# A change to a kernel

A Trainium2 kernel in Tile for eight cores. Each change is traced through the code before it is run; then its result is given, and at the end why.

## The inputs

From the reference program:

~~~python
kernel_name = 'mk_flamingo_gated_d1_seqx_r2_639a69'
~~~

The reference program's inputs, by name, type and shape, before any split over the cores:

~~~text
x: bfloat16 [2, 1024, 2048]
ctx_4096: bfloat16 [2, 2048, 2048]
g_xattn: bfloat16 [1]
g_ffn: bfloat16 [1]
L0_xattn_x1_scale: bfloat16 [1]
L0_xattn_x1_zp: bfloat16 [1]
L0_xattn_x2_scale: bfloat16 [1]
L0_xattn_x2_zp: bfloat16 [1]
L0_ffn_weight: bfloat16 [2048, 2048]
~~~

## The kernel

This version passes the check below.

~~~python
import concourse.bass as bass
import concourse.tile as tile
from concourse import mybir
from concourse.libnrt import (
    PhysicalAddress,
    get_dma_mask_from_physical,
    logical_to_physical_core_id,
)
from concourse.masks import make_identity
BF = mybir.dt.bfloat16
FH = mybir.dt.float16
F32 = mybir.dt.float32
U16 = mybir.dt.uint16
ALU = mybir.AluOpType
ACTF = mybir.ActivationFunctionType
ET = mybir.EngineType
AX = mybir.AxisListType
GROUPS = [list(range(8))]
P = 128
D = 2048
KT = D // P
NB = 4
NW = D // NB
EPS = 1e-5
MAGIC = 1024.0
KB = 1024
def input_shard_spec():
    return {
        "x": ("core_a", ("core_b", "hbm"), None),
        "ctx_4096": ("core_a", "hbm", None),
    }
def kernel(tc, ins, outs):
    nc = tc.nc
    x_d = ins["x"][0]
    ctx_d = ins["ctx_4096"][0]
    w_d = ins["L0_ffn_weight"]
    out_rows = outs[0][:, :, :].rearrange("b s d -> (b s) d").rearrange(
        "(r m p) d -> p r m d", r=8, m=2
    )
    with (
        tc.tile_pool(name="cst", bufs=1) as cst,
        tc.tile_pool(name="q2p", bufs=1) as q2p,
        tc.tile_pool(name="twp", bufs=1) as twp,
        tc.tile_pool(name="wk", bufs=1) as wk,
        tc.tile_pool(name="sm", bufs=1) as sm,
        tc.tile_pool(name="ps", bufs=1, space=bass.MemoryType.PSUM) as ps,
    ):
        q2 = [
            [q2p.tile([P, D], FH, name=f"q2_{s}_{j}", offset=4 * KB * (s * 8 + j)) for j in range(8)]
            for s in range(2)
        ]
        wr = [twp.tile([P, D], BF, name=f"w{m}", offset=4 * m * KB) for m in range(2)]
        wg = [
            [twp.tile([P, D], BF, name=f"wg{m}{t}", offset=(8 + 8 * m + 4 * t) * KB) for t in range(2)]
            for m in range(2)
        ]
        q1 = [twp.tile([P, D], FH, name=f"q1_{m}", offset=(24 + 4 * m) * KB) for m in range(2)]
        tw_b = twp.tile([P, 8, D], FH, name="tw_b", offset=32 * KB)
        tw_t = wk.tile([P, D], FH, name="tw_t")
        xt = [wk.tile([P, D], BF, name=f"x{m}") for m in range(2)]
        x2 = [wk.tile([P, D], F32, name=f"x2_{m}") for m in range(2)]
        x1 = [wk.tile([P, D], BF, name=f"x1_{m}") for m in range(2)]
        q1T = [wk.tile([P, D], FH, name=f"q1T{m}", tag=f"qT{m}") for m in range(2)]
        tw_s = wk.tile([P, 512], U16, name="tw_s")
        tw_r = wk.tile([P, 8, 512], U16, name="tw_r")
        wev = sm.tile([1, 8, 2], F32, name="wev")
        scal = sm.tile([P, 6], BF, name="scal")
        def bank(i, dt=F32, w=NW, name="bk"):
            return ps.tile([P, w], dt, name=name, tag=f"b{i}", bufs=1)
        def small(name, w=1):
            return sm.tile([P, w], F32, name=name)
        names = [
            "L0_xattn_x1_scale",
            "L0_xattn_x1_zp",
            "L0_xattn_x2_scale",
            "L0_xattn_x2_zp",
            "g_xattn",
            "g_ffn",
        ]
        with tc.manual_schedule(engines={ET.PE, ET.DVE, ET.Activation, ET.Pool}):
            def load_x(m, parts, engs):
                w = D // parts
                for h in range(parts):
                    c = slice(h * w, (h + 1) * w)
                    engs[h % len(engs)].dma_start(out=xt[m][:, c], in_=x_d[m * P : (m + 1) * P, c])
            def load_ctx(j, eng=nc.sync):
                eng.dma_start(
                    out=q2[0][j][:].bitcast(BF), in_=ctx_d[j * P : (j + 1) * P, :]
                )
            def load_scalar(i, eng):
                eng.dma_start(out=scal[:, i : i + 1], in_=ins[names[i]][:].partition_broadcast(P))
            cin = [tw_r[:], wev[:], tw_b[:]]
            for j in range(8):
                cin.append(q2[1][j][:])
            cctx = tc.collective(replica_groups=GROUPS, shared_outs=cin, sems=12)
            cc = cctx.__enter__()
            for h in range(4):
                c = slice(h * 512, (h + 1) * 512)
                (nc.scalar if h == 1 else nc.sync).dma_start(out=xt[0][:, c], in_=x_d[0:P, c])
            for i in (2, 3):
                load_scalar(i, nc.scalar)
            for i in (0, 1):
                load_scalar(i, nc.gpsimd)
            nc.scalar.preload_act_table(ACTF.Tanh)
            load_ctx(0)
            load_ctx(1)
            nc.sync.dma_start(out=xt[1][:], in_=x_d[P : 2 * P, :])
            load_ctx(2)
            apid = nc.scalar.partition_id()
            wv0 = w_d[0:1024, :].rearrange("(i r j) d -> r j i d", i=4, r=8)
            wv1 = w_d[1024:2048, :].rearrange("(i r j) d -> r j i d", i=2, r=8)
            def load_w(m):
                src = (wv0, wv1)[m][bass.ds(apid, 1), :, :, :].rearrange("r j i d -> (r j) i d")
                nc.scalar.dma_start(out=wr[m][:], in_=src)
            zero = cst.tile([P, NW], BF, name="zero")
            nc.vector.memset(zero[:], 0.0)
            idh = cst.tile([P, P], FH, name="idh")
            make_identity(nc, idh[:])
            mhalf = cst.tile([P, 1], F32, name="mhalf")
            nc.gpsimd.memset(mhalf[:], -0.5)
            noff = cst.tile([P, 1], F32, name="noff")
            nc.gpsimd.memset(noff[:], -(MAGIC + 128.0))
            ones = cst.tile([P, P], F32, name="ones")
            nc.gpsimd.memset(ones[:], 1.0)
            for i in range(4, 6):
                load_scalar(i, nc.gpsimd)
            ppid = nc.tensor.partition_id()
            qoff = [((ppid + s) % 2) * 1024 for s in range(2)]
            def warm_up(n):
                warm = bank(7, name="warm")
                for _ in range(n):
                    nc.tensor.matmul(warm[:], lhsT=zero[:, 0:P], rhs=zero[:], start=True, stop=True)
            warm_up(20)
            lst = [sm.tile([P, 4, 6], F32, name=f"st{m}") for m in range(2)]
            def ln_stats(m, rng):
                for i in rng:
                    nc.vector.bn_stats(lst[m][:, i, :], xt[m][:, i * 512 : (i + 1) * 512])
            def ln_aggr(m):
                mv = small(f"mv{m}", 2)
                nc.vector.bn_aggr(mv[:], lst[m][:].rearrange("p a b -> p (a b)"))
                return mv
            def rstd_of(mv, tag):
                v = small(f"v{tag}")
                nc.vector.tensor_scalar(v[:], mv[:, 1:2], EPS, None, ALU.add)
                r = small(f"rs{tag}")
                nc.gpsimd.tensor_tensor(r[:], v[:], mhalf[:], ALU.pow)
                return r
            ln_stats(0, range(4))
            mv0 = ln_aggr(0)
            rs0 = rstd_of(mv0, "a0")
            sf = small("sf", 6)
            nc.vector.tensor_copy(sf[:, 0:4], scal[:, 0:4])
            s1, z1, s2, z2 = (sf[:, i : i + 1] for i in range(4))
            r12 = small("r12", 4)
            nc.vector.reciprocal(r12[:], sf[:, 0:4])
            r1, r2 = r12[:, 0:1], r12[:, 2:3]
            zb = small("zb", 4)
            nc.vector.tensor_scalar(zb[:], sf[:, 0:4], MAGIC, None, ALU.add)
            zb1, zb2 = zb[:, 1:2], zb[:, 3:4]
            nzb1 = small("nzb1")
            nc.vector.tensor_scalar(nzb1[:], zb1, -1.0, None, ALU.mult)
            c12 = small("c12")
            ncz = small("ncz")
            nc.vector.tensor_mul(c12[:], s1, s2)
            def ln_quant(m, mv, r):
                a = small(f"a{m}")
                nc.vector.tensor_mul(a[:], r[:], r1)
                nb = small(f"nb{m}")
                nc.vector.scalar_tensor_tensor(
                    nb[:], mv[:, 0:1], a[:], zb1, ALU.mult, ALU.subtract
                )
                nc.vector.tensor_scalar(q1[m][:], xt[m][:], a[:], nb[:], ALU.mult, ALU.subtract)
                nc.vector.tensor_scalar(
                    q1[m][:], q1[m][:], MAGIC, MAGIC + 255.0, ALU.max, ALU.min
                )
            def q1_tp(m, b):
                t = bank(4 + b, FH, 512, name=f"tq{m}{b}")
                def one(jj):
                    sl, j = divmod(b * 4 + jj, 8)
                    nc.tensor.transpose(
                        t[:, jj * P : (jj + 1) * P],
                        q1[m][:, bass.ds(qoff[sl] + j * P, P)],
                        idh[:],
                    )
                return [lambda jj=jj: one(jj) for jj in range(4)], t
            def q1_evac(m, b, t, act):
                d = q1T[m][:, b * 512 : (b + 1) * 512]
                if act:
                    nc.scalar.activation(d, t[:], ACTF.Identity, bias=nzb1[:])
                else:
                    nc.vector.tensor_scalar(d, t[:], nzb1[:], None, ALU.add)
            s1sum = small("s1sum", 2)
            def row_sum(m):
                nc.scalar.activation(
                    x1[0][:], q1[m][:], ACTF.Identity, bias=nzb1[:], accum_out=s1sum[:, m : m + 1]
                )
            HALF = (slice(0, 1024), slice(1024, 2048))
            ALL = slice(0, D)
            def passA(j, c=ALL):
                nc.scalar.activation(
                    q2[0][j][:, c], q2[0][j][:, c].bitcast(BF), ACTF.Identity, bias=zb2, scale=r2
                )
            def clip(j, c=ALL):
                nc.vector.tensor_scalar(
                    q2[0][j][:, c], q2[0][j][:, c], MAGIC, MAGIC + 255.0, ALU.max, ALU.min
                )
            acc1 = [[None] * NB for _ in range(2)]
            def mm1(m, n, s, j):
                kk = s * 8 + j
                first = acc1[m][n] is None
                if first:
                    acc1[m][n] = [bank(m * 4 + n, name=f"acc{m}{n}"), 0]
                a = acc1[m][n]
                a[1] += 1
                nc.tensor.matmul(
                    a[0][:],
                    lhsT=q1T[m][:, kk * P : (kk + 1) * P],
                    rhs=q2[s][j][:, n * NW : (n + 1) * NW],
                    start=first,
                    stop=(a[1] == KT),
                )
            def mm_tile(m, ns, s, j):
                for n in ns:
                    mm1(m, n, s, j)
            ALLN = (0, 1, 2, 3)
            def send(j):
                for arm in tc.SwitchCoreId([ET.Pool], n=256):
                    rank = arm.logical % 8
                    mine = logical_to_physical_core_id(arm.logical, arm.node_id_4)
                    ph = logical_to_physical_core_id(
                        arm.logical - rank + (rank ^ 1), arm.node_id_4
                    )
                    pa = PhysicalAddress.from_phys(ph, node_id=arm.node_id_4)
                    cc.remote_dma(
                        q2[1][j][:],
                        q2[0][j][:],
                        remote_sem=cc.sems[j],
                        pid=pa.pnc,
                        routing_id=pa.rid,
                        dma_engine_mask=get_dma_mask_from_physical(mine, ph),
                        local_sem=cc.sems[10],
                    )
                cc.wait_inc(cc.sems[j], 16, acquire=[q2[1][j][:]])
            def passA_dve(j, c=ALL):
                nc.vector.tensor_scalar(
                    q2[0][j][:, c], q2[0][j][:, c].bitcast(BF), r2, zb2, ALU.mult, ALU.add
                )
            def passA_pool(j, c=ALL):
                nc.gpsimd.tensor_scalar(
                    q2[0][j][:, c], q2[0][j][:, c].bitcast(BF), r2, zb2, ALU.mult, ALU.add
                )
            N01 = (0, 1)
            order1 = [(0, 0), (0, 1), (0, 2), (1, 0), (1, 1), (1, 2), (0, 3), (0, 4)]
            order1 += [(0, 5), (1, 3), (1, 4), (0, 6), (1, 5), (0, 7), (1, 6), (1, 7)]
            done1 = [0, 0]
            def m0_tiles(n):
                for _ in range(n):
                    mm_tile(0, ALLN, *order1[done1[0]])
                    done1[0] += 1
            def m1_tiles(n):
                for _ in range(n):
                    mm_tile(1, N01, *order1[done1[1]])
                    done1[1] += 1
            def weave(tp, m, ns):
                i = 0
                for f in tp:
                    f()
                    mm1(m, ns[i], *order1[done1[m]])
                    i = (i + 1) % len(ns)
                    done1[m] += i == 0
            passA(0)
            for h in HALF:
                passA_pool(1, h)
            ln_quant(0, mv0, rs0)
            clip(0)
            send(0)
            tps, tts = zip(*[q1_tp(0, b) for b in range(4)])
            for f in tps[0] + tps[1] + tps[2]:
                f()
            q1_evac(0, 0, tts[0], True)
            clip(1, HALF[0])
            q1_evac(0, 1, tts[1], False)
            ln_stats(1, (0,))
            clip(1, HALF[1])
            send(1)
            q1_evac(0, 2, tts[2], True)
            ln_stats(1, (1, 2))
            m0_tiles(1)
            passA(2, HALF[0])
            passA_pool(2, HALF[1])
            weave(tps[3], 0, ALLN)
            clip(2, HALF[0])
            clip(2, HALF[1])
            q1_evac(0, 3, tts[3], True)
            send(2)
            for j in (3, 4, 5):
                load_ctx(j, nc.gpsimd)
            ln_stats(1, (3,))
            mv1 = ln_aggr(1)
            rs1 = rstd_of(mv1, "a1")
            row_sum(0)
            load_w(0)
            ln_quant(1, mv1, rs1)
            m0_tiles(4)
            tps, tts = zip(*[q1_tp(1, b) for b in range(4)])
            for b in range(4):
                if b < 2:
                    for f in tps[b]:
                        f()
                else:
                    weave(tps[b], 1, N01)
                q1_evac(1, b, tts[b], b % 2 == 0)
            load_w(1)
            passA_dve(3)
            clip(3)
            send(3)
            load_ctx(6, nc.gpsimd)
            passA_dve(4)
            clip(4)
            send(4)
            load_ctx(7, nc.gpsimd)
            wsum = small("wsum", 2)
            nc.scalar.activation(x1[0][:], wr[0][:], ACTF.Abs, accum_out=wsum[:, 0:1])
            row_sum(1)
            nc.scalar.activation(x1[0][:], wr[1][:], ACTF.Abs, accum_out=wsum[:, 1:2])
            m1_tiles(2)
            m0_tiles(1)
            m1_tiles(1)
            m0_tiles(1)
            m1_tiles(1)
            id4 = idh[:].rearrange("p (j i) -> p j i", i=4)
            id2 = idh[:].rearrange("p (j i) -> p i j", i=2)
            pm = [cst.tile([P, 32], BF, name=f"pm{i}") for i in range(2)]
            em = [cst.tile([P, P], BF, name=f"em{i}") for i in range(2)]
            pf = cst.tile([P, 32], F32, name="pf")
            nc.gpsimd.tensor_scalar(
                em[0][:].rearrange("p (i j) -> p i j", i=2), id2, 2.0, 0.0, ALU.mult, ALU.add
            )
            nc.gpsimd.tensor_scalar(
                em[1][:].rearrange("p (i j) -> p i j", i=2), id2, -2.0, 0.0, ALU.mult, ALU.add
            )
            nc.vector.tensor_copy(pf[:], id4[:, :, 0])
            for i in range(1, 4):
                nc.vector.scalar_tensor_tensor(
                    pf[:], id4[:, :, i], float(4**i), pf[:], ALU.mult, ALU.add
                )
            for i, f in enumerate((1.0, 3.0)):
                nc.vector.tensor_scalar(pm[i][:], pf[:], f, None, ALU.mult)
            passA_dve(5)
            clip(5)
            send(5)
            ws_ps = bank(7, name="wsps")
            nc.tensor.matmul(ws_ps[0:1, 0:2], lhsT=ones[:, 0:1], rhs=wsum[:], start=True, stop=True)
            wl = sm.tile([1, 2], F32, name="wl")
            nc.scalar.copy(wl[:], ws_ps[0:1, 0:2])
            winc = cc.remote_dma_broadcast_einops(
                wev[:], wl[:], remote_sem=cc.sems[8], repeat="R p f -> S p R f"
            )
            cc.wait_inc(cc.sems[8], winc, acquire=[wev[:]])
            passA_dve(6)
            clip(6)
            send(6)
            tg = small("tg", 2)
            nc.vector.tensor_copy(sf[:, 4:6], scal[:, 4:6])
            nc.scalar.activation(tg[:], sf[:, 4:6], ACTF.Tanh)
            nc.vector.tensor_mul(c12[:], c12[:], tg[:, 0:1])
            nc.vector.scalar_tensor_tensor(ncz[:], c12[:], -1.0, zb2, ALU.mult, ALU.mult)
            xb = small("xb", 2)
            nc.vector.tensor_scalar(xb[:], s1sum[:], ncz[:], None, ALU.mult)
            passA_dve(7)
            clip(7)
            send(7)
            for m in range(2):
                nc.scalar.activation(
                    x2[m][:], xt[m][:], ACTF.Identity, bias=xb[:, m : m + 1]
                )
            m0_tiles(1)
            m1_tiles(1)
            m0_tiles(2)
            cmean = small("cmean")
            thr = small("thr", 2)
            wb_ps = bank(7, name="wbps")
            nc.tensor.matmul(
                wb_ps[:, 0:16],
                lhsT=ones[0:1, :],
                rhs=wev[:].rearrange("p a b -> p (a b)"),
                start=True,
                stop=True,
            )
            nc.vector.reduce_sum(cmean[:], wb_ps[:, 0:16], axis=AX.X)
            nc.vector.tensor_scalar(
                cmean[:], cmean[:], 1.0 / float(D * D), 1e-5, ALU.mult, ALU.max
            )
            nc.vector.tensor_scalar(thr[:, 0:1], cmean[:], 0.5, None, ALU.mult)
            nc.vector.tensor_scalar(thr[:, 1:2], cmean[:], -0.5, None, ALU.mult)
            for m in range(2):
                nc.vector.tensor_scalar(wg[m][0][:], wr[m][:], thr[:, 0:1], None, ALU.is_gt)
                nc.vector.tensor_scalar(wg[m][1][:], wr[m][:], thr[:, 1:2], None, ALU.is_lt)
            m0_tiles(3)
            m1_tiles(1)
            wp_ps = bank(6, name="wpps")
            for k in range(KT):
                for t in range(2):
                    nc.tensor.matmul(
                        wp_ps[:, k * 32 : (k + 1) * 32],
                        lhsT=wg[0][t][:, k * P : (k + 1) * P],
                        rhs=pm[t][:],
                        start=(t == 0),
                        stop=(t == 1),
                    )
            nc.scalar.copy(tw_s[:], wp_ps[:])
            tinc = cc.remote_dma_broadcast_einops(
                tw_r[:], tw_s[:], remote_sem=cc.sems[9], repeat="R p f -> S p R f"
            )
            cc.wait_inc(cc.sems[9], tinc, acquire=[tw_r[:]])
            for q in range(4):
                wt_ps = bank((7, 6)[q % 2], name=f"wtps{q % 2}")
                for k4 in range(4):
                    k = q * 4 + k4
                    for t in range(2):
                        nc.tensor.matmul(
                            wt_ps[:, k4 * P : (k4 + 1) * P],
                            lhsT=wg[1][t][:, k * P : (k + 1) * P],
                            rhs=em[t][:],
                            start=(t == 0),
                            stop=(t == 1),
                        )
                nc.scalar.copy(tw_t[:, q * 512 : (q + 1) * 512], wt_ps[:])
                if q < 2:
                    m0_tiles(1 if q == 0 else KT - done1[0])
                else:
                    m1_tiles(1)
            binc = cc.remote_dma_broadcast_einops(
                tw_b[:], tw_t[:], remote_sem=cc.sems[11], repeat="R p f -> S p R f"
            )
            cc.wait_inc(cc.sems[11], binc, acquire=[tw_b[:]])
            cc.wait_inc(
                cc.sems[10],
                128,
                acquire_for_writing=[q2[0][j][:] for j in range(8)],
                block_collective=True,
            )
            m1_tiles(KT - done1[1])
            cctx.__exit__(None, None, None)
            ssum = [small(f"ssum{m}", 8) for m in range(2)]
            nmu = [small(f"nmu{m}") for m in range(2)]
            for m, mv in enumerate((mv0, mv1)):
                nc.vector.tensor_scalar(nmu[m][:], mv[:, 0:1], -1.0, None, ALU.mult)
            sq = [wk.tile([P, NW], BF, name=f"sq{i}") for i in range(2)]
            mf = [wk.tile([P, 1024], BF, name=f"mf{i}") for i in range(2)]
            MOPS = (ALU.max, ALU.min)
            def evac1(m, n):
                c = slice(n * NW, (n + 1) * NW)
                nc.vector.scalar_tensor_tensor(
                    x1[m][:, c], acc1[m][n][0][:], c12[:], x2[m][:, c], ALU.mult, ALU.add,
                    accum_out=ssum[m][:, n : n + 1],
                )
                nc.scalar.activation(
                    sq[n % 2][:], x1[m][:, c], ACTF.Square, bias=nmu[m][:],
                    accum_out=ssum[m][:, 4 + n : 5 + n],
                )
                if n % 2 == 1:
                    for i, op in enumerate(MOPS):
                        h = slice((n // 2) * 512, (n // 2 + 1) * 512)
                        nc.vector.tensor_tensor(
                            mf[i][:, h], x1[m][:, (n - 1) * NW : n * NW], x1[m][:, c], op
                        )
            coef = [None, None]
            def ln2(m):
                mx = small(f"mx{m}", 2)
                for i, op in enumerate(MOPS):
                    f = mf[i]
                    nc.vector.tensor_tensor(f[:, 0:512], f[:, 0:512], f[:, 512:1024], op)
                for i, op in enumerate(MOPS):
                    f = mf[i]
                    nc.vector.tensor_tensor(f[:, 0:256], f[:, 0:256], f[:, 256:512], op)
                mv = small(f"mv2{m}", 2)
                mm = small(f"mm2{m}", 2)
                nc.vector.tensor_reduce(
                    mm[:], ssum[m][:].rearrange("p (a b) -> p a b", a=2), axis=AX.X, op=ALU.add
                )
                nc.vector.tensor_reduce(mx[:, 0:1], mf[0][:, 0:256], axis=AX.X, op=MOPS[0])
                nc.vector.tensor_scalar(mv[:], mm[:], 1.0 / D, None, ALU.mult)
                nc.vector.tensor_reduce(mx[:, 1:2], mf[1][:, 0:256], axis=AX.X, op=MOPS[1])
                dm = small(f"dm{m}")
                nc.vector.tensor_add(dm[:], mv[:, 0:1], nmu[m][:])
                nv = small(f"nv{m}")
                nc.vector.scalar_tensor_tensor(
                    nv[:], dm[:], dm[:], mv[:, 1:2], ALU.mult, ALU.subtract
                )
                v = small(f"vb{m}")
                nc.vector.tensor_scalar(v[:], nv[:], -1.0, EPS, ALU.mult, ALU.add)
                r = small(f"rsb{m}")
                nc.gpsimd.tensor_tensor(r[:], v[:], mhalf[:], ALU.pow)
                d = small(f"d{m}", 2)
                nc.vector.tensor_scalar(d[:], mx[:], mv[:, 0:1], None, ALU.subtract)
                am = small(f"am{m}")
                nc.vector.scalar_tensor_tensor(
                    am[:], d[:, 1:2], -1.0, d[:, 0:1], ALU.mult, ALU.max
                )
                nc.vector.tensor_scalar(am[:], am[:], r[:], 1e-5, ALU.mult, ALU.max)
                s = small(f"s2{m}")
                nc.vector.reciprocal(s[:], am[:])
                a = small(f"a2{m}")
                nc.vector.tensor_scalar(a[:], s[:], r[:], 127.0, ALU.mult, ALU.mult)
                b = small(f"b2{m}")
                nc.vector.tensor_scalar(b[:], mv[:, 0:1], a[:], -(MAGIC + 128.0), ALU.mult, ALU.add)
                q = wk.tile([P, D], FH, name=f"qa{m}")
                for h in range(2):
                    c = slice(h * 1024, (h + 1) * 1024)
                    nc.vector.tensor_scalar(q[:, c], x1[m][:, c], a[:], b[:], ALU.mult, ALU.subtract)
                    nc.vector.tensor_scalar(
                        q[:, c], q[:, c], MAGIC, MAGIC + 255.0, ALU.max, ALU.min
                    )
                coef[m] = small(f"cf{m}")
                nc.vector.tensor_scalar(
                    coef[m][:], am[:], cmean[:], 0.5 / 127.0, ALU.mult, ALU.mult
                )
                nc.vector.tensor_mul(coef[m][:], coef[m][:], tg[:, 1:2])
                return q
            aT = [None, None]
            def aT_transpose(m, q, banks):
                aT[m] = wk.tile([P, D], FH, name=f"aT{m}", tag=f"qT{m}")
                for b in range(4):
                    t = bank(banks[b], FH, 512, name=f"ta{m}{b}")
                    for jj in range(4):
                        kk = b * 4 + jj
                        nc.tensor.transpose(
                            t[:, jj * P : (jj + 1) * P], q[:, kk * P : (kk + 1) * P], idh[:]
                        )
                    d = aT[m][:, b * 512 : (b + 1) * 512]
                    if b % 2 == 0:
                        nc.scalar.activation(d, t[:], ACTF.Identity, bias=noff[:])
                    else:
                        nc.vector.tensor_scalar(d, t[:], noff[:], None, ALU.add)
            twf = [None] * NB
            def convert(n):
                twf[n] = twp.tile([P, KT, NW], FH, name=f"twf{n}", offset=16 * KB * n)
                for h in range(2):
                    i = 2 * n + h
                    o = twf[n][:, :, h * 256 : (h + 1) * 256].bitcast(U16).rearrange(
                        "p k (r j) -> p r k j", r=8
                    )
                    nc.vector.tensor_scalar(
                        o,
                        tw_r[:].rearrange("p r (k j) -> p r k j", j=32),
                        14 - 2 * i,
                        0xC000,
                        ALU.logical_shift_left,
                        ALU.bitwise_and,
                    )
            def tw_rhs(n, k, lo, hi):
                if n < 2:
                    return twf[n][:, k, lo:hi]
                c = k * P + (n - 2) * 64
                return tw_b[:, lo // 64 : hi // 64, c : c + 64]
            ots = {}
            def stage2(m, n, lo, hi, b):
                acc = bank(b, name=f"acc2_{b}")
                for k in range(KT):
                    nc.tensor.matmul(
                        acc[:, 0 : hi - lo],
                        lhsT=aT[m][:, k * P : (k + 1) * P],
                        rhs=tw_rhs(n, k, lo, hi),
                        start=(k == 0),
                        stop=(k == KT - 1),
                    )
                o = wk.tile([P, hi - lo], BF, name=f"o{m}{n}{lo}")
                c = slice(n * NW + lo, n * NW + hi)
                nc.vector.scalar_tensor_tensor(
                    o[:], acc[:, 0 : hi - lo], coef[m][:], x1[m][:, c], ALU.mult, ALU.add
                )
                ots[(m, n, lo)] = o
            for n in range(NB):
                evac1(0, n)
            convert(0)
            qa0 = ln2(0)
            for n in (2, 3):
                for i in range(KT):
                    mm1(1, n, *order1[i])
                    if n == 3 and i == 13:
                        aT_transpose(0, qa0, (0, 1, 2, 3))
            convert(1)
            evac1(1, 0)
            evac1(1, 1)
            evac1(1, 2)
            evac1(1, 3)
            stage2(0, 0, 0, NW, 2)
            qa1 = ln2(1)
            stage2(0, 1, 0, NW, 3)
            stage2(0, 2, 0, NW, 0)
            stage2(0, 3, 0, NW, 1)
            aT_transpose(1, qa1, (4, 5, 6, 7))
            stage2(1, 0, 0, NW, 2)
            stage2(1, 1, 0, NW, 3)
            stage2(1, 2, 0, 256, 6)
            stage2(1, 2, 256, NW, 1)
            stage2(1, 3, 0, 256, 7)
            stage2(1, 3, 256, 384, 0)
            stage2(1, 3, 384, NW, 2)
        order = [(0, n, 0, NW) for n in range(4)] + [(1, n, 0, NW) for n in range(2)]
        order += [(1, 2, 0, 256), (1, 2, 256, 512), (1, 3, 0, 256), (1, 3, 256, 384), (1, 3, 384, 512)]
        pid = nc.sync.partition_id()
        land = []
        off = 0
        for i, (m, n, lo, hi) in enumerate(order):
            land.append(q2p.tile([P, 8, hi - lo], BF, name=f"land{i}", offset=off))
            off += 16 * (hi - lo)
        with tc.collective(
            replica_groups=GROUPS, shared_outs=[L[:] for L in land], sems=len(order)
        ) as cc:
            for i, (m, n, lo, hi) in enumerate(order):
                L = land[i]
                o = ots[(m, n, lo)]
                for arm in tc.SwitchCoreId([ET.Pool], n=256):
                    rank = arm.logical % 8
                    base = arm.logical - rank
                    phys = [logical_to_physical_core_id(base + r, arm.node_id_4) for r in range(8)]
                    masks = [get_dma_mask_from_physical(phys[r], phys[0]) for r in range(8)]
                    if rank == 0:
                        if i == 0:
                            cc.wait_entry_barrier(synchronizes=[L[:]])
                        cc.wait_inc(
                            cc.sems[i],
                            sum(bin(masks[r]).count("1") for r in range(1, 8)),
                            acquire=[L[:]],
                        )
                    else:
                        pa = PhysicalAddress.from_phys(phys[0], node_id=arm.node_id_4)
                        cc.remote_dma(
                            L[:, rank, :],
                            o[:],
                            remote_sem=cc.sems[i],
                            pid=pa.pnc,
                            routing_id=pa.rid,
                            dma_engine_mask=masks[rank],
                        )
                cs = slice(n * NW + lo, n * NW + hi)
                nc.sync.dma_start(
                    out=out_rows[:, 1:8, m, cs], in_=L[:, 1:8, :], cond=(pid == 0)
                )
                nc.scalar.dma_start(out=out_rows[:, 0, m, cs], in_=o[:])
~~~

## The check

Each version is built for the chip and then run in the instruction-level simulator with its race detector on. The run must end, and the outputs must be finite and agree with the reference within bounds. A version can fail by a data race, a semaphore race, a deadlock, NaN or inf, wrong values, a read of memory that it has not written, or a refusal by the build. The simulator fills memory that was never written with NaN and refuses most reads of bytes that still belong to an earlier tile. Tile gives a tile its slot at its first write; tiles of one tag take their slots in the order in which the code first writes them, while other ready work may be reordered; a deadlock over slots is found when the kernel is built.

## Change 1, to the kernel above

~~~diff
--- before.py
+++ after.py
@@ -106,6 +106,7 @@
             load_ctx(1)
             nc.sync.dma_start(out=xt[1][:], in_=x_d[P : 2 * P, :])
             load_ctx(2)
+            load_ctx(3)
             apid = nc.scalar.partition_id()
             wv0 = w_d[0:1024, :].rearrange("(i r j) d -> r j i d", i=4, r=8)
             wv1 = w_d[1024:2048, :].rearrange("(i r j) d -> r j i d", i=2, r=8)
@@ -174,7 +175,7 @@
                     q1[m][:], q1[m][:], MAGIC, MAGIC + 255.0, ALU.max, ALU.min
                 )
             def q1_tp(m, b):
-                t = bank(4 + b, FH, 512, name=f"tq{m}{b}")
+                t = bank(4 + ((0, 1, 2, 3), (0, 2, 1, 3))[m][b], FH, 512, name=f"tq{m}{b}")
                 def one(jj):
                     sl, j = divmod(b * 4 + jj, 8)
                     nc.tensor.transpose(
@@ -250,8 +251,8 @@
                     q2[0][j][:, c], q2[0][j][:, c].bitcast(BF), r2, zb2, ALU.mult, ALU.add
                 )
             N01 = (0, 1)
-            order1 = [(0, 0), (0, 1), (0, 2), (1, 0), (1, 1), (1, 2), (0, 3), (0, 4)]
-            order1 += [(0, 5), (1, 3), (1, 4), (0, 6), (1, 5), (0, 7), (1, 6), (1, 7)]
+            order1 = [(0, 0), (0, 1), (0, 2), (1, 0), (0, 3), (1, 1), (1, 2), (1, 3)]
+            order1 += [(0, 4), (0, 5), (1, 4), (0, 6), (1, 5), (0, 7), (1, 6), (1, 7)]
             done1 = [0, 0]
             def m0_tiles(n):
                 for _ in range(n):
@@ -274,60 +275,60 @@
             ln_quant(0, mv0, rs0)
             clip(0)
             send(0)
-            tps, tts = zip(*[q1_tp(0, b) for b in range(4)])
-            for f in tps[0] + tps[1] + tps[2]:
+            tp0, tt0 = zip(*[q1_tp(0, b) for b in range(4)])
+            for f in tp0[0] + tp0[2]:
                 f()
-            q1_evac(0, 0, tts[0], True)
+            q1_evac(0, 0, tt0[0], True)
             clip(1, HALF[0])
-            q1_evac(0, 1, tts[1], False)
+            q1_evac(0, 2, tt0[2], True)
             ln_stats(1, (0,))
             clip(1, HALF[1])
             send(1)
-            q1_evac(0, 2, tts[2], True)
-            ln_stats(1, (1, 2))
+            ln_stats(1, (1, 2, 3))
             m0_tiles(1)
             passA(2, HALF[0])
             passA_pool(2, HALF[1])
-            weave(tps[3], 0, ALLN)
+            weave(tp0[1], 0, ALLN)
             clip(2, HALF[0])
             clip(2, HALF[1])
-            q1_evac(0, 3, tts[3], True)
+            mv1 = ln_aggr(1)
+            passA(3, HALF[0])
+            passA_pool(3, HALF[1])
+            rs1 = rstd_of(mv1, "a1")
             send(2)
-            for j in (3, 4, 5):
-                load_ctx(j, nc.gpsimd)
-            ln_stats(1, (3,))
-            mv1 = ln_aggr(1)
-            rs1 = rstd_of(mv1, "a1")
+            q1_evac(0, 1, tt0[1], True)
+            clip(3, HALF[0])
+            clip(3, HALF[1])
             row_sum(0)
+            load_ctx(4, nc.gpsimd)
+            ln_quant(1, mv1, rs1)
+            send(3)
+            load_ctx(5, nc.gpsimd)
+            m0_tiles(3)
+            for f in tp0[3]:
+                f()
+            q1_evac(0, 3, tt0[3], True)
+            tp1, tt1 = zip(*[q1_tp(1, b) for b in range(4)])
+            weave(tp1[0], 0, ALLN)
+            q1_evac(1, 0, tt1[0], True)
             load_w(0)
-            ln_quant(1, mv1, rs1)
-            m0_tiles(4)
-            tps, tts = zip(*[q1_tp(1, b) for b in range(4)])
-            for b in range(4):
-                if b < 2:
-                    for f in tps[b]:
-                        f()
-                else:
-                    weave(tps[b], 1, N01)
-                q1_evac(1, b, tts[b], b % 2 == 0)
+            weave(tp1[2], 0, ALLN)
+            q1_evac(1, 2, tt1[2], False)
+            for b in (1, 3):
+                weave(tp1[b], 1, N01)
+                q1_evac(1, b, tt1[b], b == 1)
             load_w(1)
-            passA_dve(3)
-            clip(3)
-            send(3)
-            load_ctx(6, nc.gpsimd)
             passA_dve(4)
             clip(4)
             send(4)
-            load_ctx(7, nc.gpsimd)
+            for j in (6, 7):
+                load_ctx(j, nc.gpsimd)
+            row_sum(1)
             wsum = small("wsum", 2)
             nc.scalar.activation(x1[0][:], wr[0][:], ACTF.Abs, accum_out=wsum[:, 0:1])
-            row_sum(1)
             nc.scalar.activation(x1[0][:], wr[1][:], ACTF.Abs, accum_out=wsum[:, 1:2])
-            m1_tiles(2)
-            m0_tiles(1)
-            m1_tiles(1)
-            m0_tiles(1)
-            m1_tiles(1)
+            m1_tiles(3)
+            m0_tiles(2)
             id4 = idh[:].rearrange("p (j i) -> p j i", i=4)
             id2 = idh[:].rearrange("p (j i) -> p i j", i=2)
             pm = [cst.tile([P, 32], BF, name=f"pm{i}") for i in range(2)]
@@ -349,6 +350,8 @@
             passA_dve(5)
             clip(5)
             send(5)
+            m0_tiles(1)
+            m1_tiles(2)
             ws_ps = bank(7, name="wsps")
             nc.tensor.matmul(ws_ps[0:1, 0:2], lhsT=ones[:, 0:1], rhs=wsum[:], start=True, stop=True)
             wl = sm.tile([1, 2], F32, name="wl")
@@ -374,9 +377,9 @@
                 nc.scalar.activation(
                     x2[m][:], xt[m][:], ACTF.Identity, bias=xb[:, m : m + 1]
                 )
-            m0_tiles(1)
             m1_tiles(1)
             m0_tiles(2)
+            m1_tiles(1)
             cmean = small("cmean")
             thr = small("thr", 2)
             wb_ps = bank(7, name="wbps")
@@ -396,7 +399,7 @@
             for m in range(2):
                 nc.vector.tensor_scalar(wg[m][0][:], wr[m][:], thr[:, 0:1], None, ALU.is_gt)
                 nc.vector.tensor_scalar(wg[m][1][:], wr[m][:], thr[:, 1:2], None, ALU.is_lt)
-            m0_tiles(3)
+            m0_tiles(2)
             m1_tiles(1)
             wp_ps = bank(6, name="wpps")
             for k in range(KT):
~~~

### Trace

1. The diff, in order.
- `load_ctx(3)` joins the sync queue; it writes `q2[0][3]`.
- `q1_tp` takes its bank from a table: m=0 keeps b→4,5,6,7; m=1 becomes b→4,6,5,7.
- `order1` is permuted.
- The m=0 transposes are issued in the order 0, 2, then 1 (woven), then 3. Evacuation of b=1 moves from DVE to ACT.
- All of `ln_stats(1)`, `ln_aggr` and `rstd_of` come earlier. Tile 3 is prepared half on ACT and half on Pool, and `send(3)` is earlier.
- `load_ctx(4)` to `load_ctx(7)` are spread over the Pool queue; `load_w(0)` is later.
- The m=1 transposes are issued 0, 2, 1, 3, two woven with m=0 and two with m=1. `row_sum(1)` precedes both Abs passes.
- The `m0_tiles`/`m1_tiles` counts change in five places.

2. Is each context tile loaded, prepared and sent once? Loads: 0, 1, 2, 3 on sync; 4, 5, 6, 7 on gpsimd. Preparation: `passA(0)`, `passA_pool(1, h)` twice, halves of 2 and of 3, then `passA_dve` for 4 to 7; the removed `passA_dve(3)`/`clip(3)` are replaced by four half calls. Sends 0 to 7 each occur once, so `cc.sems[10]` still reaches 8×16 = 128, as its `wait_inc` asks, and each `cc.sems[j]` gets one 16.

3. Tile 3 in detail. ACT rewrites columns 0:1024 in place and Pool 1024:2048; the ranges are disjoint. `r2` and `zb2` come from DVE writes much earlier in the code. Pool operands are all SBUF, with the same form as `passA_pool(2, HALF[1])`. Both halves are clipped before `send(3)`. `q2[0][3]` lies at 12 KiB of `q2p`, and only the later `land` tiles share those bytes, so an early load overwrites nothing live.

4. Is `order1` still a permutation? It reads (0,0) (0,1) (0,2) (1,0) (0,3) (1,1) (1,2) (1,3) (0,4) (0,5) (1,4) (0,6) (1,5) (0,7) (1,6) (1,7). Each s has j = 0..7 once, so all 16 K-blocks appear.

5. Counts, m=0. `m0_tiles(1)` gives 1, `weave(tp0[1])` 2, `m0_tiles(3)` 5, weaves of `tp1[0]` and `tp1[2]` 6 and 7, `m0_tiles(2)` 9, after `send(5)` 10, after `send(7)` 12, `m0_tiles(2)` 14. At q=0 it is 15, and at q=1 `KT - done1[0]` = 1 makes 16. Since `weave` with ALLN runs four mm1 calls, it advances exactly one tile.

6. Counts, m=1. Each N01 weave makes four calls, i wraps twice, so two tiles: 4 after both. `m1_tiles(3)` gives 7, then 2 gives 9, then 1 and 1 give 11, then 1 gives 12. q=2 and q=3 give 14, and `KT - done1[1]` = 2 closes at 16 before `cctx.__exit__`. `stop=(a[1] == KT)` is reached in every accumulator, and banks 6 and 7 for n=2,3 still run all 16 entries afterwards.

7. Does a matmul read a block of `q1T` not yet evacuated? Blocks kk 0–3 come from b=0, 4–7 from b=1, 8–11 from b=2, 12–15 from b=3. For m=0, indices 0 to 7 use kk 0, 1, 2, 8, 3, 9, 10, 11: only b=0 and b=2, both evacuated before `m0_tiles(1)`. Index 8 uses kk=4, after `q1_evac(0, 1, ...)`. Index 10 uses kk=12, after `q1_evac(0, 3, ...)`. For m=1 the weaves use kk 0, 1, 2, 8, from b=0 and b=2, whose evacuations precede the loop `for b in (1, 3)`. This is exactly why the order became 0, 2, 1, 3, and the reads are covered.

8. PSUM slots. Bank 4: tq00, tq10, acc10. Bank 5: tq01, tq12, acc11. Bank 6: tq02, tq11, then `wpps`. Bank 7: warm, tq03, tq13, then `wsps`. The first mm1 into acc10 comes in `weave(tp1[1], 1, N01)`, after `q1_evac(1, 0, ...)`; acc11 follows `q1_evac(1, 2, ...)`. With the old table tq11 would have sat in bank 5 while acc11 was opened there; the new table puts it in 6. Is a bank then shared by an open group and transposes? `tp1[1]` writes bank 6 against matmuls in 4 and 5; `tp1[3]` writes 7; the m=0 weaves write 5, 4 and 5 against 0–3. The Trainium skill's PSUM page says `first_mm` clears only the bank × quadrants written, so no open sum loses its bits.

9. Could the engines cycle? ACT order: evac(0,0), evac(0,2), `passA(2, HALF[0])`, `passA(3, HALF[0])`, evac(0,1), `row_sum(0)`, evac(0,3), evac(1,0), `load_w(0)`, evac(1,1). DVE order: clip 1 with stats between, clip 2, `ln_aggr(1)`, the add inside `rstd_of`, clip 3, `ln_quant(1)`, evac(1,2), evac(1,3), tile 4. Pool: pool halves of 2 and 3, the pow for `rs1`, send 2, load 4, send 3, load 5, send 4.
The pow needs DVE's `v`, which sits behind clip 2; clip 2 needs ACT and Pool halves issued ahead of the pow. Clip 3 needs Pool's half 3, also ahead. `send(2)` needs only clip 2. No edge returns.

10. PE against Pool and the peer. `m0_tiles(3)` needs clip 2, the received tile 0 and clip 3. The `tp1[0]` weave needs `q1[1]` and received tile 1; `tp1[2]` needs received tile 2. DVE's evac(1,2) thus waits for the peer's `send(2)`, but that send depends only on clip 2 there, ahead of any such evacuation. `send(3)` depends on clip 3, also ahead of evac(1,2). `m0_tiles(2)` at indices 7, 8 needs received tile 3 and clip 4; `passA_dve(4)` follows evac(1,3), whose transposes precede those matmuls on PE. Later, the (0,5) matmul before `ws_ps` needs only clip 5, and (1,4) comes after `send(4)`. The exchange closes on both cores.

11. Moved scratch and weights. `row_sum(0)`, `row_sum(1)` and both Abs passes write `x1[0]` on ACT as scratch, with none reading it; the accumulators `s1sum` and `wsum` are separate columns. `row_sum(1)` reads `q1[1]`, written by `ln_quant(1)` earlier. `load_w` writes `wr` before either Abs pass, and Tile orders the DMA against them. `ln_stats(1, (1, 2, 3))` plus `(0,)` fills all four rows before `bn_aggr`.

12. Values. ACT's evacuation of b=1 adds the same `nzb1` as the DVE form. K-blocks are merely summed in another fp32 order, with both operands using the same kk. `tps` and `tts` have no remaining reader, and all new operands are existing forms.

13. No fault was found. The riskiest access is acc11's first matmul into bank 5, closed by `q1_evac(1, 2, tt1[2], False)` standing ahead of the m=1 weaves, together with the new bank table. The forecast is that the version passes; the remaining doubt is builder behaviour over the reordered Pool waits.

Verdict before the run: it passes the check (chance of passing: 90 in 100).

### Result

The version passed the check.

## Why change 1 passed

A near version deadlocked:

~~~text
concourse.bass_interp.DeadlockException: Deadlock detected!
Tile acc11_1379 (needed by I-1380, InstMatmult from kernel.py::216) is waiting for a slot of tag 'b5' of pool 'ps' (bufs=1); all of that tag's slots are held by tq11_1353.
If the tiles on a line above must be live at the same time, raise bufs= for their tag or give some of them another tag.
Core 0, ins I-1381, InstMatmult from kernel.py::181 deadlocked waiting for instruction I-1380, InstMatmult from kernel.py::216 to start in instruction I-1381
Core 0, ins I-1382, InstMatmult from kernel.py::216 deadlocked waiting for instruction I-1381, InstMatmult from kernel.py::181 to start in instruction I-1382
[cut]
~~~

From that version to this one:

~~~diff
--- before.py
+++ after.py
@@ -176,5 +176,5 @@
                 )
             def q1_tp(m, b):
-                t = bank(4 + b, FH, 512, name=f"tq{m}{b}")
+                t = bank(4 + ((0, 1, 2, 3), (0, 2, 1, 3))[m][b], FH, 512, name=f"tq{m}{b}")
                 def one(jj):
                     sl, j = divmod(b * 4 + jj, 8)
~~~

The place most easily broken is `weave(tp1[b], 1, N01)` for b = 1. It alternates transposes into `tq11` with the first matmuls into acc10 and acc11. Acc11 is `bank(m * 4 + n)` = bank 5, tag `b5`, and every such tag has `bufs=1`.

With `4 + b`, `tq11` also sits in `b5`. Its first transpose takes the slot; acc11's matmul, after the second transpose, needs it. `tq11` frees it only after `q1_evac(1, 1, ...)`, which needs all four transposes, and the last two stand behind that matmul on PE. The near version's message says this: acc11_1379 waits for tag `b5`, "held by tq11_1353", and transpose I-1381 waits for I-1380 to start. The rule comes from the message and the code.

The table `((0, 1, 2, 3), (0, 2, 1, 3))[m][b]` moves `tq11` to bank 6 and `tq12` to bank 5. `tq12` is filled in a weave with m=0 matmuls (banks 0 to 3) and drained by `q1_evac(1, 2, tt1[2], False)` before acc11 opens. `tq10` likewise leaves bank 4 before acc10. Bank 6's earlier holder, `tq02`, is drained by `q1_evac(0, 2, tt0[2], True)`. In the m=1 weaves the transposes use banks 6 and 7, the matmuls 4 and 5.

The near version failed on slots, so no program from it reached a chip; this version on a chip: not run.

The trace in hindsight. The forecast was right. Step 8 decided it: it placed `tq11` in bank 6, `tq12` in bank 5, and saw that the old table would clash with acc11, though it did not spell out the one-slot wait that makes the clash a deadlock. Recounting steps 5 to 7 confirms their totals and kk blocks.

False words: steps 9 and 10, "`send(2)` needs only clip 2" and "depends only on clip 2 there". On Pool it also stands behind the pow of `rstd_of(mv1, "a1")`, which needs `ln_aggr(1)` and DVE's add after clip 2. Step 10, "needs only clip 5": (0,5) also reads kk=5 of `q1T[0]`, from `q1_evac(0, 1, ...)`. Neither adds a cycle.

Step 13's "reordered Pool waits" is loose too: the `cc.wait_inc` inside `send` only declares a count and executes nothing on Pool, and the one with `block_collective=True` was not moved. What was reordered on Pool is compute, sends and loads, and the pass settles that doubt for the build and simulator.

To carry over. When transposes are woven with matmuls that open new accumulators under a `tc.manual_schedule` that lists PE, list the PSUM tag of each on both sides of the weave: with `bufs=1` and PE's order so fixed, a transpose tile still being filled must not share a tag with an accumulator first written between its transposes.
